# A change to a kernel

A Trainium2 kernel in raw Bass. Each change is traced through the code before it is run; then its result is given, and at the end why.

## The inputs

From the reference program:

~~~python
kernel_name = 'mk_seq_postln_d2_jaxref_r8_3ea232'
~~~

The reference program's inputs, by name, type and shape:

~~~text
L0_attn_x: float32 [4, 512, 256]
L0_attn_wq: float32 [256, 256]
L0_attn_wk: float32 [256, 64]
L0_attn_wv: float32 [256, 64]
L0_attn_wo: float32 [256, 256]
L0_attn_sink: float32 [1, 16, 1, 1]
L0_ffn_w_gate: int8 [256, 1024]
L0_ffn_w_up: int8 [256, 1024]
L0_ffn_w_down: int8 [1024, 256]
L0_ffn_s_gate: float32 [1024]
L0_ffn_s_up: float32 [1024]
L0_ffn_s_down: float32 [256]
L1_attn_w_qkv: float32 [768, 256]
L1_attn_b_qkv: float32 [768]
L1_attn_w_out: float32 [256, 256]
L1_attn_b_out: float32 [256]
L1_ffn_gate_w: float32 [16, 256]
L1_ffn_w1: bfloat16 [16, 176, 256]
L1_ffn_w2: bfloat16 [16, 256, 176]
L1_ffn_w3: bfloat16 [16, 176, 256]
L1_ffn_sw1: bfloat16 [352, 256]
L1_ffn_sw2: bfloat16 [256, 352]
L1_ffn_sw3: bfloat16 [352, 256]
~~~

## The kernel

This version passes the check below. Parts that the changes do not touch are left out, as marked.

~~~python
import numpy as np
import concourse.bass as bass
from concourse import mybir
from contextlib import ExitStack
F32, F32R, BF16 = mybir.dt.float32, mybir.dt.float32r, mybir.dt.bfloat16
I8, I32, U32 = mybir.dt.int8, mybir.dt.int32, mybir.dt.uint32
ALU = mybir.AluOpType
ACT = mybir.ActivationFunctionType
AX = mybir.AxisListType
P = 128
B, T, C = 4, 512, 256
NT, KC = T // P, C // P
H, HD = 16, 16
KVH0 = 4
HALF_WINDOW = 64
NG, GH = 4, 4
NQKV = (C + 2 * KVH0 * HD, 3 * C)
QKH = (H + KVH0, 2 * H)
INTER = 1024
NI = INTER // P
E, I = 16, 176
SHARED = 2
NE = E + SHARED
IH = I // 2
TOK = B * T
CX = C + 2
TT = B * NT
NS = (2 * TOK + E * (P - 1)) // P
EPS = 1e-5
SCALE = HD ** -0.5
MASKED = -1e30
STACK = 64
SHIFT = 3 * HD
PAIRS = H // 2
def key_tile_queries(layer, kt):
    if layer == 1:
        return kt * P, T - kt * P
    lo, hi = max(0, kt * P - HALF_WINDOW), min(T, (kt + 1) * P + HALF_WINDOW)
    return lo, hi - lo
def query_tile_keys(layer, t):
    if layer == 1:
        return 0, (t + 1) * P
    return key_tile_queries(0, t)
def unseen(layer, kt):
    if layer == 1:
        return [(kt * P, (kt + 1) * P, 0, 1)]
    q0, n = key_tile_queries(0, kt)
    middle = kt * P + HALF_WINDOW
    return [(q0, middle, q0 + HALF_WINDOW - kt * P, 1), (middle, q0 + n, 0, -1)]
PARTS = ([[(0, 0), (1, 192)], [(2, 0), (3, 256)]],
         [[(0, 0)], [(1, 0), (3, 384)], [(2, 0)]])
PART_COLS = tuple([sum(key_tile_queries(l, kt)[1] for kt, _ in part) for part in PARTS[l]] for l in (0, 1))
PROB_BUFS = 3
IDLE_HEAD, IDLE_STACK, IDLE_TAIL, IDLE_FFN = 6, 6, 4, 4
IDLE_LOAD, IDLE_IN_HEAD, IDLE_IN_STACK = 8, 2, 4
PV_LAG = 6
# ... lines 57 to 63 stand in the diff
        self.sem, self.per, self.primed, self.before = sem, per, primed, before
    def at(self, turn, n):
        return self.sem, turn * self.per + (n + self.before + self.primed)
PEELED = 7
STEPS = 8
STEP_TURNS = (NS - PEELED) // STEPS
def run_steps(eng, step):
    assert PEELED + STEPS * STEP_TURNS == NS
    def straight(q):
        step(q, q % 4, lambda stage: 0 <= q - stage < NS, lambda stage: (q - stage) // 4)
    for q in range(PEELED):
        straight(q)
    for m in range(STEP_TURNS):
        for i in range(PEELED, PEELED + STEPS):
            step(m * STEPS + i, i % 4, lambda stage: True, lambda stage: m * (STEPS // 4) + (i - stage) // 4)
    for q in range(NS, NS + 3):
        straight(q)
def rotary_tables():
    half = HD // 2
    inv = (np.float32(1.0) / np.float32(10000.0) ** (np.arange(half, dtype=np.float32) / np.float32(half))).astype(np.float32)
    f = np.arange(T, dtype=np.float32)[:, None] * inv[None, :]
    c, s = np.cos(f).astype(np.float32), np.sin(f).astype(np.float32)
    cos = np.stack([c, c], -1).reshape(T, HD)
    sin = np.stack([-s, s], -1).reshape(T, HD)
    return np.ascontiguousarray(np.concatenate([cos, sin], 1))
def build(nc, x, wqkv0, wo0, sink, w_gate, w_up, w_down, s_gate, s_up, s_down,
          wqkv1, b_qkv, wo1, b_out, gate_w, w13, w2, rotary, out):
    ctx = ExitStack()
    scope = [ctx]
    def sb(name, shape, dt=F32):
        return scope[-1].enter_context(nc.sbuf_tensor(name, shape, dt))
    def signal(name, per, primed=0):
        return Signal(ctx.enter_context(nc.semaphore(name)), per, primed)
    def staged(name, *raises):
        sem = ctx.enter_context(nc.semaphore(name))
        return [Signal(sem, sum(raises), 0, sum(raises[:i])) for i in range(len(raises))]
    xs_dram = nc.dram_tensor("slot_x", (NS * P, CX), F32, kind="Internal").ap()
    ys_dram = nc.dram_tensor("token_y", (2 * TOK + 2 * NS * P, C), F32, kind="Internal").ap()
    with ctx:
        ps = ctx.enter_context(nc.psum_tensor("ps", [P, 8, 512], F32))
        ident = sb("ident", [P, P])
        ident_r = sb("ident_r", [P, P], F32R)
        ident_b = sb("ident_b", [P, P], BF16)
# ... lines 107 to 234 left out
        HEAD_SLOT = NG + 2 - HEAD_STEPS // N1
# ... lines 236 to 244 left out
        SPLITS = ("o0", "x1", "x2", "o1")
# ... lines 246 to 248 left out
        qkv, roped, st_hi, st_lo, v_put = (staged(n, k, k) for n, k in (
            ("qkv", NT), ("roped", NT), ("st_hi", 2 * NT), ("st_lo", 2 * NT), ("v_put", NT)))
# ... lines 251 to 261 left out
        proj = staged("proj", NT, NT)
        var_done, rstd_done = (staged(n, NT, NT, NT) for n in ("var", "rstd"))
# ... lines 264 to 269 left out
        dve_step = signal("dve_step", DVE_STEPS)
# ... lines 271 to 295 left out
        def _(sp):
# ... lines 297 to 301 left out
            def batch(b, last):
                for l in (0, 1):
# ... lines 304 to 308 left out
                    if l == 0 and not last:
# ... lines 310 to 343 left out
        def _(pool):
# ... lines 345 to 439 left out
            def batch(b, last):
                def rstd_of(i):
                    for t in range(NT):
                        pool.wait_ge(*var_done[i].at(b, t + 1))
# ... lines 444 to 451 left out
                for l in (0, 1):
                    if l == 1 and last:
# ... lines 454 to 458 left out
                    for g in range(NG):
                        for p, part in enumerate(PARTS[l]):
# ... lines 461 to 471 left out
                            if l == 1 and g + 2 >= HEAD_SLOT and not last:
                                head_step(b + 1, (g + 2 - HEAD_SLOT) * N1 + p)
                    if l == 1 and last:
# ... lines 475 to 513 left out
        def _(act):
# ... lines 515 to 517 left out
            act.dma_start(sg_sb[:], s_gate).then_inc(consts_in.sem, 16)
            act.dma_start(su_sb[:], s_up).then_inc(consts_in.sem, 16)
            act.dma_start(sd_sb[:], s_down.partition_broadcast(P)).then_inc(consts_in.sem, 16)
            act.dma_start(gw_raw[:], gate_w.rearrange("(k p) e -> p k e", p=P)).then_inc(gw_in.sem, 16)
            def load_table(i, func):
                act.activation(table_out[:, i:i + 1], table_in[:], func)
            act.wait_ge(start_dve.sem, 1)
            load_table(3, ACT.Exp)
            for row in (0, 32):
                act.dma_start(bias_raw[row:row + 1, 0:3 * C], b_qkv.unsqueeze(0)).then_inc(bias_in.sem, 16)
                act.dma_start(bias_raw[row:row + 1, 3 * C:4 * C], b_out.unsqueeze(0)).then_inc(bias_in.sem, 16)
            act.wait_ge(w_in[0].sem, 16)
            act.activation(wqkv_s[0][:, 0, :, :], w_raw[0][:], ACT.Copy).then_inc(w_hi.sem, 1)
            def split_hi(b, n, t, bank0=6):
                act.wait_ge(*tr[n].at(b, t + 1))
                act.activation(xT[:, 0, :, t * P:(t + 1) * P],
                               ps[:, bank0 + t % 2, 0:C].rearrange("p (k q) -> p k q", k=KC),
                               ACT.Copy).then_inc(hi[n].sem, 1)
            def logits_out(turn):
                act.wait_ge(*logits.at(turn, 1))
                act.activation(logit_all[:, turn * NT:(turn + 1) * NT, :], ps[:, 0, 0:NT * E].rearrange("p (t e) -> p t e", e=E), ACT.Copy).then_inc(logit_kept.sem, 1)
            def head_step(b, k):
                if k < NT:
                    split_hi(b, "x0", k, bank0=0)
                if 1 <= k <= NT:
                    act.wait_ge(*qkv[0].at(b, k))
                    act.activation(qkv_tile(0, k - 1), ps[:, 2, 0:NQKV[0]], ACT.Copy).then_inc(qkv_out.sem, 1)
            def stack(b, l, t):
                act.wait_ge(*roped[l].at(b, t + 1))
                if t >= 1:
                    act.wait_ge(*q_tr[l].at(b, t))
                q = rot_tile(l, t)[:, 0:C].rearrange("p (h d) -> p h d", d=HD)
                act.activation(q_st[l][:, :, 0:2 * HD].rearrange("p h (r d) -> p h r d", r=2),
                               q.unsqueeze(2).to_broadcast([P, H, 2, HD]), ACT.Copy).then_inc(st_hi[l].sem, 1)
                if t >= 1:
                    act.wait_ge(*k_tr[l].at(b, t))
                nk = QKH[l] - H
                k = rot_tile(l, t)[:, C:C + nk * HD].rearrange("p (h d) -> p h d", d=HD)
                if l == 1:
                    kd = k_st[:, :, 0:4 * HD].rearrange("p h (r d) -> p h r d", r=2)[:, :, :, 0:HD]
                    act.activation(kd, k.unsqueeze(2).to_broadcast([P, H, 2, HD]), ACT.Copy).then_inc(st_hi[l].sem, 1)
                else:
                    kk = k_st[:, 0:2 * KVH0, :].rearrange("p (h r) s -> p h r s", r=2)
# ... lines 561 to 568 stand in the diff
                               ACT.Copy).then_inc(q_out[l].sem, 1)
                n_blk = (KVH0, PAIRS)[l]
                act.wait_ge(*k_tr[l].at(b, t + 1))
                act.activation(kT[STACK:P, 1:2 * n_blk:2, t * P:(t + 1) * P],
                               ps[STACK:P, K_BANK[l]:K_BANK[l] + 2, :].rearrange("p a (n q) -> p (a n) q", q=P)[:, 0:n_blk, :],
                               ACT.Copy).then_inc(k_odd[l].sem, 1)
            def batch(b, last):
                def norm(i, t):
                    act.wait_ge(*rstd_done[i].at(b, t + 1))
                    act.activation(x_all[:, b * NT + t, 0:C], x_all[:, b * NT + t, 0:C], ACT.Identity, bias=shift[:, t:t + 1],
                                   scale=rstd[:, t:t + 1]).then_inc(normed[i].sem, 1)
                def norm_split(i, n):
                    norm(i, 0)
                    for t in range(1, NT):
                        norm(i, t)
                        split_hi(b, n, t - 1)
                    split_hi(b, n, NT - 1)
                def attention(l):
                    n_parts = len(PARTS[l])
                    if l == 1:
                        if b == 0:
                            act.wait_ge(made.sem, MADE)
                        norm_split(1, "x2")
                        for t in range(NT):
                            act.wait_ge(*qkv[1].at(b, t + 1))
# ... lines 594 to 599 stand in the diff
                        if g >= 2:
                            act.wait_ge(*sh_row[g - 2][l].at(b, 2 * 16))
                        act.activation(shift_row[:, g % 2, :], ps[0:GH, 7, :], ACT.Copy).then_inc(sh_out[l].sem, 1)
                    def oT_copy(g):
                        act.wait_ge(*pv[l].at(b, (g + 1) * n_parts))
                        if g >= 1:
                            act.wait_ge(*o_tr[l].at(b, g))
                        act.activation(oT[:], ps[:, 6, :], ACT.Copy).then_inc(oT_out[l].sem, 1)
                    for s in range(NG + 2):
                        if l == 0 and b == 0 and s == 2:
                            act.wait_ge(w_lo.sem, 4)
                            act.wait_ge(bias_split.sem, 4)
                        if s == 1:
                            shift_out(0)
                        if l == 0 and s < 2 and b >= 1:
                            for t in (2 * s, 2 * s + 1):
                                split_hi(b - 1, "x3", t, bank0=4)
                        if l == 0 and s == NG + 1 and b >= 1:
                            logits_out(b - 1)
                        g = s - 2
                        if g < 0:
                            continue
                        for p in range(n_parts):
                            n = PART_COLS[l][p]
                            part = g * n_parts + p
                            if part >= PROB_BUFS:
                                act.wait_ge(*pv[l].at(b, part - PROB_BUFS + 1))
                            for j in range(GH):
                                i = part * GH + j
                                act.wait_ge(*scored[l].at(b, i + 1))
                                act.activation(prob[:, part % PROB_BUFS, j, 0:n], ps[:, 3 + i % 3, 0:n], ACT.Exp,
                                               scale=SCALE).then_inc(exped[l].sem, 1)
                                if p == 0 and j == SHIFT_AT - 1 and s <= NG:
                                    shift_out(s - 1)
                                if p == 1 and j == 1 and g >= 1:
                                    oT_copy(g - 1)
                            if l == 1 and s >= HEAD_SLOT and not last:
# ... lines 637 to 645 stand in the diff
                    act.wait_ge(*gated.at(b, m + 1))
                    if m >= 2:
                        act.wait_ge(*fused.at(b, m - 1))
                    act.activation(gate_sb[:, m % 2, :], ps[:, m % 2, :], ACT.Silu,
                                   scale=sg_sb[:, m:m + 1]).then_inc(silued.sem, 1)
                    if m >= 1:
                        act.wait_ge(*fused.at(b, m))
                        act.activation(fT[:, 0, m - 1, :], fuse_sb[:, (m - 1) % 2, :], ACT.Copy).then_inc(f_hi.sem, 1)
                act.wait_ge(*fused.at(b, NI))
# ... lines 655 to 664 stand in the diff
                head_step(0, k)
            act.wait_ge(made.sem, MADE_EARLY)
# ... lines 667 to 672 stand in the diff
            batch(B - 1, True)
            for t in range(NT):
                split_hi(B - 1, "x3", t, bank0=4)
            logits_out(B - 1)
            act.wait_ge(*logit_kept.at(B - 1, 1))
            act.activation(score[:], logit_all[:], ACT.Exp, scale=-1.0).then_inc(exp_l.sem, 1)
            load_table(2, ACT.Silu)
            def shared_in_hi(t):
                act.wait_ge(xg_tr.sem, t + 1)
                act.activation(xgT[:, 0, :, t % 4 * P:(t % 4 + 1) * P],
                               ps[:, (2, 7)[t % 2], 0:C].rearrange("p (k q) -> p k q", k=KC), ACT.Copy).then_inc(xg_hi.sem, 1)
            shared_in_hi(0)
            shared_in_hi(1)
            for u in range(U + 1):
                if u % 2 == 0 and u // 2 + 2 < TT:
                    shared_in_hi(u // 2 + 2)
                if u < U:
                    act.wait_ge(sh_up.sem, u + 1)
                    act.activation(act_a[:, u % 2, :], ps[:, u % 2, 0:I], ACT.Silu).then_inc(sh_silu.sem, 1)
                if u >= 1:
                    act.wait_ge(sh_htr.sem, u)
                    act.activation(hT[:, (u - 1) % 2, 0, :, :],
                                   ps[0:IH, 3 + (u - 1) % 2, 0:2 * P].rearrange("p (k q) -> p k q", k=2),
                                   ACT.Copy).then_inc(sh_hhi.sem, 1)
                if u < U:
                    if u == 0:
                        act.wait_ge(slotted.sem, 1)
                    act.activation(diag_w[:, u // 2, u % 2, :], ident[:], ACT.Copy,
                                   scale=topw_all[:, u // 2, u % 2:u % 2 + 1]).then_inc(diag_put.sem, 1)
            def scalar_step(q, r, on, before):
                if on(0):
                    act.wait_ge(xs_tr.sem, q + 1)
                    act.activation(xsT[:, r % 2, 0, :, :], ps[:, 3 + r % 2, 0:C].rearrange("p (k n) -> p k n", k=KC),
                                   ACT.Copy).then_inc(xs_hi.sem, 1)
                if on(1):
                    act.wait_ge(e_up.sem, q)
                    act.activation(act_a[:, (r - 1) % 2, :], ps[:, (r - 1) % 2, 0:I], ACT.Silu).then_inc(e_silu.sem, 1)
                if on(2):
                    act.wait_ge(e_htr.sem, q - 1)
                    act.activation(hT[:, (r - 2) % 2, 0, :, :], ps[0:IH, 5 + (r - 2) % 2, 0:2 * P].rearrange("p (k n) -> p k n", k=2),
                                   ACT.Copy).then_inc(e_hhi.sem, 1)
            run_steps(act, scalar_step)
            y_rows = ys_dram[0:2 * TOK, :].rearrange("(t p k) c -> p t k c", p=P, k=2)
# ... lines 716 to 725 left out
        def _(dve):
# ... lines 727 to 736 left out
            def split_lo(b, n, t, bank0=6):
                dve.wait_ge(*hi[n].at(b, t + 1))
                dve.tensor_tensor(out=xT[:, 1, :, t * P:(t + 1) * P],
                                  in0=ps[:, bank0 + t % 2, 0:C].rearrange("p (k q) -> p k q", k=KC),
                                  in1=xT[:, 0, :, t * P:(t + 1) * P].bitcast(F32),
                                  op=ALU.subtract).then_inc(lo[n].sem, 1)
# ... lines 743 to 772 left out
            def stack(b, l, t):
                nk = QKH[l] - H
                dve.wait_ge(*roped[l].at(b, t + 1))
                dve.wait_ge(*st_hi[l].at(b, 2 * t + 1))
                q = rot_tile(l, t)[:, 0:C].rearrange("p (h d) -> p h d", d=HD)
                dve.tensor_tensor(out=q_st[l][:, :, 2 * HD:3 * HD], in0=q, in1=q_st[l][:, :, 0:HD].bitcast(F32),
                                  op=ALU.subtract).then_inc(st_lo[l].sem, 1)
                dve.wait_ge(*st_hi[l].at(b, 2 * t + 2))
                k = rot_tile(l, t)[:, C:C + nk * HD].rearrange("p (h d) -> p h d", d=HD)
                if l == 1:
                    dve.tensor_tensor(out=k_st[:, :, HD:2 * HD], in0=k, in1=k_st[:, :, 0:HD].bitcast(F32),
                                      op=ALU.subtract).then_inc(st_lo[l].sem, 1)
                else:
                    kk = k_st[:, 0:2 * KVH0, :].rearrange("p (h r) s -> p h r s", r=2)
                    dve.tensor_tensor(out=kk[:, :, :, HD:2 * HD], in0=k.unsqueeze(2).to_broadcast([P, KVH0, 2, HD]),
                                      in1=kk[:, :, :, 0:HD].bitcast(F32), op=ALU.subtract).then_inc(st_lo[l].sem, 1)
                if t >= 1:
                    k_copy(b, l, t - 1)
            def k_copy(b, l, t):
                n_blk = (KVH0, PAIRS)[l]
                dve.wait_ge(*k_tr[l].at(b, t + 1))
                dve.tensor_copy(kT[0:STACK, 0:2 * n_blk:2, t * P:(t + 1) * P],
                                ps[0:STACK, K_BANK[l]:K_BANK[l] + 2, :].rearrange("p a (n q) -> p (a n) q", q=P)[:, 0:n_blk, :]
                                ).then_inc(k_even[l].sem, 1)
            def head_step(b, k):
                if k < NT:
                    split_lo(b, "x0", k, bank0=0)
                if k >= 2:
                    rope(b, 0, k - 2)
            def batch(b, last):
                steps = [0]
                def then(ins, carrier=False):
                    steps[0] += 1
                    ins.then_inc(dve_step.sem, 1)
                    dve.wait_ge(*dve_step.at(b, steps[0]))
                    if carrier:
                        dve.memset(carry[:, 0:1], 0.0)
                def norm(i, ready, scale):
                    for t in range(NT):
                        dve.wait_ge(*ready.at(b, t + 1))
                        y = ps[:, SUM_BANKS[i][t], 0:C]
                        if scale is not None:
                            then(dve.tensor_tensor(out=y_tmp[:, t % 2, :], in0=y, in1=scale, op=ALU.mult))
                            y = y_tmp[:, t % 2, :]
                        then(dve.tensor_tensor(out=x_tile(b, t), in0=y, in1=x_tile(b, t), op=ALU.add))
                        then(dve.bn_stats(out=stats[:, t, :], in_=x_tile(b, t)), carrier=True)
# ... lines 819 to 831 stand in the diff
                        rope(b, 1, 0)
                        for t in range(NT):
                            if t + 1 < NT:
                                rope(b, 1, t + 1)
                            stack(b, 1, t)
                        k_copy(b, 1, NT - 1)
                    def normalise(g):
                        dve.wait_ge(*o_tr[l].at(b, g + 1))
                        o4 = ps[:, 7, :].rearrange("p (t h d) -> p t h d", t=NT, d=32)
                        dve.reciprocal(rden[:], o4[:, :, :, HD]).then_inc(rden_done[l].sem, 1)
                        dve.wait_ge(*rden_done[l].at(b, g + 1))
                        dve.tensor_tensor(
                            out=o_sb[:, :, g * GH * HD:(g + 1) * GH * HD].rearrange("p t (h d) -> p t h d", d=HD),
                            in0=o4[:, :, :, 0:HD], in1=rden[:].unsqueeze(3).to_broadcast([P, NT, GH, HD]),
                            op=ALU.mult).then_inc(o_put[l].sem, 1)
                    for s in range(NG + 2):
                        if s < NG:
                            for i, (t, j) in enumerate(MAX_ITEMS[l]):
                                n = query_tile_keys(l, t)[1]
                                mh = MAX_HEADS[l][t]
                                k = s * n_items + i
                                dve.wait_ge(*raw_score[l].at(b, k + 1))
                                dve.tensor_reduce(out=negmax[:, t, s * GH + j * mh:s * GH + (j + 1) * mh],
                                                  in_=ps[:, k % 3, 0:mh * n].rearrange("p (h n) -> p h n", n=n),
                                                  axis=AX.X, op=ALU.max, negate=True).then_inc(maxed[l].sem, 1)
                        if l == 0 and s < 2 and b >= 1:
                            for t in (2 * s, 2 * s + 1):
                                split_lo(b - 1, "x3", t, bank0=4)
                        ahead = l == 1 and s >= HEAD_SLOT and not last
                        if ahead:
                            head_step(b + 1, (s - HEAD_SLOT) * N1)
                        if s >= 3:
                            normalise(s - 3)
# ... lines 865 to 872 stand in the diff
                for m in range(NI):
                    dve.wait_ge(*silued.at(b, m + 1))
                    dve.wait_ge(*upped.at(b, m + 1))
                    if m >= 2:
                        dve.wait_ge(*f_lo.at(b, m - 1))
                    dve.scalar_tensor_tensor(out=fuse_sb[:, m % 2, :], in0=ps[:, 2 + m % 2, :], scalar=su_sb[:, m:m + 1],
                                             in1=gate_sb[:, m % 2, :], op0=ALU.mult, op1=ALU.mult).then_inc(fused.sem, 1)
                norm(1, down, sd_sb[:])
                if b == 0:
                    dve.wait_ge(made.sem, MADE)
                attention(1)
                norm(2, proj[1], None)
                assert steps[0] == DVE_STEPS, steps[0]
            for k in range(HEAD_STEPS):
                head_step(0, k)
            dve.wait_ge(made.sem, MADE_EARLY)
            dve.wait_ge(start_dve.sem, 2)
            for t in range(NT):
                stack(0, 0, t)
            k_copy(0, 0, NT - 1)
            for b in range(B - 1):
                batch(b, False)
            batch(B - 1, True)
            for t in range(NT):
                split_lo(B - 1, "x3", t, bank0=4)
            n_place = [0]
            def after(ins):
                n_place[0] += 1
                ins.then_inc(place.sem, 1)
                dve.wait_ge(place.sem, n_place[0])
            dve.wait_ge(exp_l.sem, 1)
            after(dve.tensor_scalar(out=score[:], in0=score[:], scalar1=1.0, scalar2=None, op0=ALU.add))
            after(dve.reciprocal(score[:], score[:]))
            for t in range(TT):
                ins = dve.max(out=top8[:, t, :], in_=score[:, t, :])
            after(ins)
            for t in range(TT):
                ins = dve.max_index(out=idx8[:, t, :], in_max=top8[:, t, :], in_values=score[:, t, :])
            after(ins)
            dve.tensor_tensor(out=tsum[:], in0=top8[:, :, 0], in1=top8[:, :, 1], op=ALU.add)
            after(dve.tensor_copy(idxf[:], idx8[:, :, 0:2]))
            dve.reciprocal(tsum[:], tsum[:])
            for s in (0, 1):
# ... lines 916 to 1006 left out
        def _(pe):
# ... lines 1008 to 1010 left out
            def keep_clock(bank, n):
                for _ in range(n):
                    pe.matmul(ps[:, bank, :], ident_b[:], idle_b[:], start=True, stop=True)
# ... lines 1014 to 1046 left out
            def stack_tr(b, l, t):
                n_blk = (KVH0, PAIRS)[l]
                pe.wait_ge(*st_lo[l].at(b, 2 * t + 1))
                if t >= 1:
                    pe.wait_ge(*q_out[l].at(b, t))
                elif l == 0:
                    pe.wait_ge(*qkv_out.at(b, NT))
                for n in range(PAIRS):
                    ins = pe.matmul(ps[:, 2 + n // 4, (n % 4) * P:(n % 4 + 1) * P],
                                    q_st[l][:, 2 * n:2 * n + 2, :].rearrange("p h s -> p (h s)"), ident_r[:],
                                    start=True, stop=True)
                ins.then_inc(q_tr[l].sem, 1)
                pe.wait_ge(*st_lo[l].at(b, 2 * t + 2))
                if t >= 1:
                    pe.wait_ge(*k_even[l].at(b, t))
                    pe.wait_ge(*k_odd[l].at(b, t))
                for n in range(n_blk):
                    ins = pe.matmul(ps[:, K_BANK[l] + n // 4, (n % 4) * P:(n % 4 + 1) * P],
                                    k_st[:, 2 * n:2 * n + 2, :].rearrange("p h s -> p (h s)"), ident_r[:],
                                    start=True, stop=True)
                ins.then_inc(k_tr[l].sem, 1)
            def batch(b, last):
                def attention(l):
                    n_parts, n_items = len(PARTS[l]), len(MAX_ITEMS[l])
                    if l == 1:
                        split_tr(b, "x2", x_all[:, b * NT:(b + 1) * NT, :], normed[1].at(b, NT - 1), NT - 2)
                        for t in range(NT):
# ... lines 1074 to 1082 left out
                            if t == 2:
                                pe.wait_ge(*lo["x2"].at(b, NT))
                                stack_tr(b, 1, 0)
                        for t in range(1, NT):
                            stack_tr(b, 1, t)
                            if t < NT - 1:
                                pe.wait_ge(*roped[1].at(b, NT - 1))
                                keep_clock(0, IDLE_STACK)
                        keep_clock(0, IDLE_HEAD)
# ... lines 1092 to 1100 left out
                        mh = MAX_HEADS[l][t]
                        dst = ps[:, bank, 0:mh * n].rearrange("p (h n) -> p h n", n=n)
                        if l == 0:
                            m0 = k0 - (t * P - HALF_WINDOW)
                            pe.matmul(dst, ident_b[:], band[:, m0:m0 + n].unsqueeze(1).to_broadcast([P, mh, n]),
                                      start=True, stop=False, skip_group_check=True)
                        else:
                            pe.matmul(dst[:, :, n - P:n], ident_b[:], causal_q[:].unsqueeze(1).to_broadcast([P, mh, P]),
                                      start=True, stop=False, skip_group_check=True)
                        for jj in range(mh):
                            h = g * GH + j * mh + jj
                            ins = pe.matmul(dst[:, jj, :], qT[:, h // 2, t * P:(t + 1) * P], kT[:, k_block(h), k0:k0 + n],
                                            start=False, stop=True, skip_group_check=True)
                        ins.then_inc(raw_score[l].sem, 1)
                    def score_item(g, i):
                        p, j = i // GH, i % GH
                        h = g * GH + j
                        item = g * n_parts * GH + i
                        if item >= 3:
                            pe.wait_ge(*exped[l].at(b, item - 2))
                        for kt, col in PARTS[l][p]:
                            q0, n = key_tile_queries(l, kt)
                            ins = pe.matmul(ps[:, 3 + item % 3, col:col + n],
                                            kT[:, k_block(h), kt * P:(kt + 1) * P], qT[:, h // 2, q0:q0 + n], start=True, stop=True,
                                            skip_group_check=True)
                        ins.then_inc(scored[l].sem, 1)
                    def pv_part(g, p):
                        pe.wait_ge(*kept[l].at(b, g * n_parts + p + 1))
                        if p == 0 and g >= 1:
                            pe.wait_ge(*oT_out[l].at(b, g))
                        for i, (kt, off) in enumerate(PARTS[l][p]):
                            q0, n = key_tile_queries(l, kt)
                            for j in range(GH):
                                h = g * GH + j
                                ins = pe.matmul(ps[32 * j:32 * j + 32, 6, q0:q0 + n],
                                                v_aug[l][:, kt, h // 4 if l == 0 else h, :],
                                                prob[:, (g * n_parts + p) % PROB_BUFS, j, off:off + n], start=(p == 0 and i == 0),
                                                stop=(p == n_parts - 1 and i == len(PARTS[l][p]) - 1), skip_group_check=True)
                        ins.then_inc(pv[l].sem, 1)
                    def o_transposes(g):
                        pe.wait_ge(*oT_out[l].at(b, g + 1))
                        if g >= 1:
                            pe.wait_ge(*o_put[l].at(b, g))
# ... lines 1144 to 1149 stand in the diff
                    pe.wait_ge(*v_put[l].at(b, NT))
                    def shift_tr(s):
                        pe.wait_ge(*maxed[l].at(b, s * n_items))
                        if s >= 2:
                            pe.wait_ge(*sh_out[l].at(b, s - 1))
                        if s >= 4:
                            pe.wait_ge(*o_put[l].at(b, s - 3))
                        for t in range(NT):
                            ins = pe.matmul(ps[0:GH, 7, t * P:(t + 1) * P], negmax[:, t, (s - 1) * GH:s * GH], ident_r[:],
                                            start=True, stop=True)
                        ins.then_inc(sh_tr[l].sem, 1)
                    for s in range(NG + 2):
                        g = s - 2
                        if l == 0 and s == 2 and b >= 1:
                            pe.wait_ge(*lo["x3"].at(b - 1, NT))
                        if g >= 0:
                            pe.wait_ge(*sh_row[g][l].at(b, 2 * 16))
                        for i in range(max(n_items, n_parts * GH)):
                            if g >= 0 and i < n_parts * GH:
                                score_item(g, i)
                            if s < NG and i < n_items:
                                raw_item(s, i)
                            if i == SHIFT_AT and 1 <= s <= NG:
                                shift_tr(s)
                            if l == 0 and s == NG and i == n_items - 1 and b >= 1:
                                router(b - 1)
                            if l == 1 and s >= HEAD_SLOT and i % GH == GH - 1 and i // GH < n_parts and not last:
                                head_step(b + 1, (s - HEAD_SLOT) * N1 + i // GH)
                            item = g * n_parts * GH + i - PV_LAG
                            if g >= 0 and i < n_parts * GH and item >= 0 and item % GH == GH - 1:
                                pv_part(*divmod(item // GH, n_parts))
                            if g >= 1 and i == GH + 3:
                                if s <= NG:
                                    pe.wait_ge(*sh_out[l].at(b, s))
                                o_transposes(g - 1)
                        if l == 0 and s < 2 and b >= 1:
                            if s == 0:
                                pe.wait_ge(*normed[2].at(b - 1, NT))
                            for t in (2 * s, 2 * s + 1):
# ... lines 1189 to 1194 stand in the diff
                        pe.wait_ge(w_lo.sem, 4)
                        pe.wait_ge(gw_split.sem, 2)
                        pe.wait_ge(bias_split.sem, 4)
# ... lines 1198 to 1204 stand in the diff
                        bank = SUM_BANKS[2 * l][t]
# ... lines 1206 to 1218 stand in the diff
                    split_tr(b, "x1", x_all[:, b * NT:(b + 1) * NT, :], normed[0].at(b, t + 1), t)
                pe.wait_ge(w_int8.sem, 48)
                keep_clock(0, IDLE_FFN)
                pe.wait_ge(*lo["x1"].at(b, NT))
                for m in range(NI):
                    for w, bank0, sig, free in ((wg_sb, 0, gated, silued), (wu_sb, 2, upped, fused)):
                        if m >= 2:
                            pe.wait_ge(*free.at(b, m - 1))
                        for part in (0, 1):
                            for k in range(KC):
                                ins = pe.matmul(ps[:, bank0 + m % 2, :], w[:, k, m * P:(m + 1) * P], xT[:, part, k, :],
                                                start=(part + k == 0), stop=(part == 1 and k == KC - 1))
                        ins.then_inc(sig.sem, 1)
                for t in range(NT):
                    for m in range(NI):
                        if t == 0:
                            pe.wait_ge(*f_lo.at(b, m + 1))
                        for part in (0, 1):
                            ins = pe.matmul(ps[:, SUM_BANKS[1][t], 0:C], fT[:, part, m, t * P:(t + 1) * P], wd_sb[:, m, :],
                                            start=(m + part == 0), stop=(m == NI - 1 and part == 1))
                    ins.then_inc(down.sem, 1)
                    if t >= 2:
                        split_tr(b, "x2", x_all[:, b * NT:(b + 1) * NT, :], normed[1].at(b, t - 1), t - 2)
                attention(1)
            keep_clock(7, IDLE_LOAD)
            for k in range(HEAD_STEPS):
                if k == 1:
                    pe.wait_ge(w_lo.sem, 1)
                head_step(0, k)
                keep_clock(7, IDLE_IN_HEAD)
            pe.wait_ge(made.sem, MADE_EARLY)
            for t in range(NT):
                stack_tr(0, 0, t)
                keep_clock(7, IDLE_IN_STACK)
            for b in range(B - 1):
                batch(b, False)
            batch(B - 1, True)
            pe.wait_ge(*normed[2].at(B - 1, NT))
            for t in range(NT):
                x3_tr(B - 1, t)
            pe.wait_ge(*lo["x3"].at(B - 1, NT))
            router(B - 1)
            def sh_input(t):
# ... lines 1262 to 1410 left out
~~~

## The check

Each version is built for the chip and then run in the instruction-level simulator with its race detector on. The run must end, and the outputs must be finite and agree with the reference within bounds. A version can fail by a data race, a semaphore race, a deadlock, NaN or inf, wrong values, a read of memory that it has not written, or a refusal by the build. The simulator fills memory that was never written with NaN and refuses most reads of bytes that still belong to an earlier tile. The race detector takes semaphore waits and drains, with what follows from them, as order. Queue order serves between TensorE's matmuls and transposes, except in the row-tile case below; on another engine it does not order a compute instruction's write after an earlier compute instruction's read, whatever the distance. It also counts as data races, when nothing orders them, two engines on one PSUM bank and 32-partition quadrant, reads included; two matmuls from different row tiles of one tiling mode into one bank and quadrant; and two Pool instructions in which different Q7 cores both read or both write the same 16 partitions, the cores being counted from each operand's start partition. A wait on an engine's compute instruction covers its earlier compute instructions. Most reads of SBUF or PSUM bytes last written under another tensor's name are refused, padding included.

## Change 1, to the kernel above

~~~diff
--- before.py
+++ after.py
@@ -57,7 +57,7 @@
 SHIFT_AT = 2
 MAX_HEADS = tuple([min(GH, 512 // query_tile_keys(l, t)[1]) for t in range(NT)] for l in (0, 1))
 MAX_ITEMS = tuple([(t, j) for t in range(NT) for j in range(GH // MAX_HEADS[l][t])] for l in (0, 1))
-SUM_BANKS = ((0, 1, 2, 3), (4, 5, 2, 3), (0, 1, 5, 0))
+SUM_BANKS = ((0, 1, 2, 3), (4, 5, 2, 3), (0, 1, 5, 7))
 K_BANK = (4, 6)
 class Signal:
     def __init__(self, sem, per, primed=0, before=0):
@@ -561,8 +561,6 @@
                     kb = k.unsqueeze(2).to_broadcast([P, KVH0, 2, HD])
                     act.activation(kk[:, :, :, 0:HD], kb, ACT.Copy)
                     act.activation(kk[:, :, :, 2 * HD:3 * HD], kb, ACT.Copy).then_inc(st_hi[l].sem, 1)
-                if t >= 1:
-                    stack_out(b, l, t - 1)
             def stack_out(b, l, t):
                 act.wait_ge(*q_tr[l].at(b, t + 1))
                 act.activation(qT[:, :, t * P:(t + 1) * P], ps[:, 2:4, :].rearrange("p a (n q) -> p (a n) q", q=P),
@@ -594,6 +592,8 @@
                             act.activation(v_aug[1][:, t, :, 0:HD], ps[:, (1, 5)[t % 2], 0:C].rearrange("p (h d) -> p h d", d=HD),
                                            ACT.Copy).then_inc(v_put[1].sem, 1)
                             stack(b, 1, t)
+                            if t >= 1:
+                                stack_out(b, 1, t - 1)
                         stack_out(b, 1, NT - 1)
                     def shift_out(g):
                         act.wait_ge(*sh_tr[l].at(b, g + 1))
@@ -637,9 +637,23 @@
                                 head_step(b + 1, (s - HEAD_SLOT) * N1 + p)
                     if l == 0:
                         load_table(0, ACT.Silu)
+                    ahead = l == 1 and not last
+                    if ahead:
+                        stack(b + 1, 0, 0)
                     oT_copy(NG - 1)
-                    for t in range(NT):
+                    if ahead:
+                        stack_out(b + 1, 0, 0)
+                        stack(b + 1, 0, 1)
+                    for t in (0, 1):
                         split_hi(b, ("o0", "o1")[l], t)
+                    if ahead:
+                        stack_out(b + 1, 0, 1)
+                    for t in (2, 3):
+                        split_hi(b, ("o0", "o1")[l], t)
+                    if ahead:
+                        for t in (2, 3):
+                            stack(b + 1, 0, t)
+                            stack_out(b + 1, 0, t)
                 attention(0)
                 norm_split(0, "x1")
                 for m in range(NI):
@@ -655,10 +669,6 @@
                 act.activation(fT[:, 0, NI - 1, :], fuse_sb[:, (NI - 1) % 2, :], ACT.Copy).then_inc(f_hi.sem, 1)
                 load_table(1, ACT.Exp)
                 attention(1)
-                if not last:
-                    for t in range(NT):
-                        stack(b + 1, 0, t)
-                    stack_out(b + 1, 0, NT - 1)
                 for t in range(NT):
                     norm(2, t)
             for k in range(HEAD_STEPS):
@@ -667,6 +677,8 @@
             act.wait_ge(start_dve.sem, 2)
             for t in range(NT):
                 stack(0, 0, t)
+                if t >= 1:
+                    stack_out(0, 0, t - 1)
             stack_out(0, 0, NT - 1)
             for b in range(B - 1):
                 batch(b, False)
@@ -819,13 +831,13 @@
                         dve.bn_aggr(out=mv[:, t, :], in_=stats[:, t, :]).then_inc(var_done[i].sem, 1)
                         if i < 2 and t >= 2:
                             split_lo(b, ("x1", "x2")[i], t - 2)
-                        if i == 2 and not last:
-                            stack(b + 1, 0, t)
+                        if i == 2 and not last and t < 2:
+                            stack(b + 1, 0, t + 2)
+                        if i == 2 and not last and t == 2:
+                            k_copy(b + 1, 0, NT - 1)
                     if i < 2:
                         for t in (NT - 2, NT - 1):
                             split_lo(b, ("x1", "x2")[i], t)
-                    if i == 2 and not last:
-                        k_copy(b + 1, 0, NT - 1)
                 def attention(l):
                     n_parts, n_items = len(PARTS[l]), len(MAX_ITEMS[l])
                     if l == 1:
@@ -865,8 +877,15 @@
                         if ahead:
                             for p in range(1, N1):
                                 head_step(b + 1, (s - HEAD_SLOT) * N1 + p)
+                    ahead = l == 1 and not last
+                    if ahead:
+                        stack(b + 1, 0, 0)
                     normalise(NG - 1)
-                    for t in range(NT):
+                    for t in (0, 1):
+                        split_lo(b, ("o0", "o1")[l], t)
+                    if ahead:
+                        stack(b + 1, 0, 1)
+                    for t in (2, 3):
                         split_lo(b, ("o0", "o1")[l], t)
                 attention(0)
                 norm(0, proj[0], None)
@@ -1144,6 +1163,8 @@
                         for t in range(NT):
                             ins = pe.transpose(ps[:, 7, t * P:(t + 1) * P], oT[:, t * P:(t + 1) * P], ident[:])
                         ins.then_inc(o_tr[l].sem, 1)
+                    if l == 0 and b >= 1:
+                        pe.wait_ge(*var_done[2].at(b - 1, 2))
                     pe.wait_ge(*q_out[l].at(b, NT))
                     pe.wait_ge(*k_even[l].at(b, NT))
                     pe.wait_ge(*k_odd[l].at(b, NT))
@@ -1189,6 +1210,9 @@
                                 x3_tr(b - 1, t)
                     for part in range(NG * n_parts - (PV_LAG + GH - 1) // GH, NG * n_parts):
                         pv_part(*divmod(part, n_parts))
+                    ahead = l == 1 and not last
+                    if ahead:
+                        stack_tr(b + 1, 0, 0)
                     o_transposes(NG - 1)
                     name = ("o0", "o1")[l]
                     if l == 0 and b == 0:
@@ -1198,7 +1222,11 @@
                         pe.wait_ge(made.sem, MADE)
                     for t in range(NT):
                         split_tr(b, name, o_sb, o_put[l].at(b, NG), t)
+                        if ahead and t == 1:
+                            stack_tr(b + 1, 0, 1)
                     for t in range(NT):
+                        if ahead and t >= 2:
+                            stack_tr(b + 1, 0, t)
                         pe.wait_ge(*lo[name].at(b, t + 1))
                         if l == 0 and t == 0 and b >= 1:
                             pe.wait_ge(*logit_kept.at(b - 1, 1))
@@ -1206,13 +1234,9 @@
                         if bank in SUM_BANKS[2 * l][:t]:
                             pe.wait_ge(*var_done[2 * l].at(b, SUM_BANKS[2 * l].index(bank) + 1))
                         product(ps[:, bank, 0:C], t, wo_s[l], 0, C, (None, bout_r)[l]).then_inc(proj[l].sem, 1)
-                        if l == 1 and t >= 1 and not last:
-                            stack_tr(b + 1, 0, t - 1)
                         if l == 0 and t >= 2:
                             split_tr(b, "x1", x_all[:, b * NT:(b + 1) * NT, :], normed[0].at(b, t - 1), t - 2)
-                    if l == 1 and not last:
-                        keep_clock(6, IDLE_TAIL)
-                        stack_tr(b + 1, 0, NT - 1)
+                    if ahead:
                         keep_clock(6, IDLE_TAIL)
                 attention(0)
                 for t in (NT - 2, NT - 1):
~~~

### Trace

**Step 1, the hunks in order.**
- `SUM_BANKS[2]` becomes (0, 1, 5, 7); the layer 1 projection of t=3 moves from bank 0 to bank 7.
- Act `stack` loses its inner `stack_out(t-1)` (qT, kT odd blocks, `q_out`, `k_odd`).
- Act layer 1 regains that call in its loop.
- Act tail of `attention`: `stack`/`stack_out` of batch b+1, layer 0, are woven among `oT_copy(3)` and the o1 `split_hi` calls.
- The old Act block after `attention(1)` is removed.
- Act's start regains `stack_out`.
- DVE `norm(2)`: stacks t+2 for t<2, `k_copy(3)` at t=2.
- DVE tail: `stack(b+1,0,0)` before `normalise(3)`, `stack(b+1,0,1)` between split_lo pairs.
- PE: new wait `var_done[2].at(b - 1, 2)`; `stack_tr` 0 before `o_transposes(3)`, 1 after `split_tr` 1, 2 and 3 before products 2 and 3; one `keep_clock(6, …)` goes.

**Step 2, Act's moved `stack_out`.** Layer 1 now runs `stack(b, 1, t)` then `if t >= 1: stack_out(b, 1, t - 1)`, and the start does the same. That is the old instruction sequence exactly. Closed.

**Step 3, can the tail deadlock?** Values are counts within a turn. HEAD_STEPS and N1 are set in lines left out, but the old code also had all ropes and qkv copies of b+1 issued in the s loop, since its `stack` calls followed it.
- Act `stack` 0 has no q_tr or k_tr wait; it gives st_hi 1, 2. DVE `stack` 0 gives st_lo 1, 2. The last `normalise` in DVE's loop is `normalise(2)`, needing o_tr 3, which PE issues at s=5.
- PE issues parts 10 and 11, then `stack_tr` 0: st_lo 1, `qkv_out` 4, st_lo 2. All come from instructions that do not wait on it. It gives q_tr 1, k_tr 1.
- Act `oT_copy(3)` needs pv 12, issued before `stack_tr` 0. PE `o_transposes(3)` then has oT_out 4. DVE `normalise(3)` gives o_put 4.
- Act `stack_out` 0 gives q_out 1, k_odd 1; `stack` 1 needs q_tr 1, k_tr 1 and gives st_hi 3, 4.
- PE `split_tr` 0, 1 need o_put 4. Act `split_hi` 0, 1, then DVE `split_lo` 0, 1 follow. DVE `stack` 1 has st_hi 3, 4, gives st_lo 3, 4, then `k_copy` 0 gives k_even 1.
- PE `stack_tr` 1 waits st_lo 3, q_out 1, st_lo 4, k_even 1, k_odd 1: all available. Act `stack_out` 1 follows, then `split_hi` 2, 3 meet PE `split_tr` 2, 3.

No cycle to this point.

**Step 4, second half of the tail.** PE products 0 and 1 precede `stack_tr` 2, so DVE `norm(2)` at t=0 finds proj 1.
It then does `stack` 2, needing st_hi 5, 6 from Act `stack` 2 (q_tr 2, k_tr 2 exist), and `k_copy` 1 gives k_even 2. PE `stack_tr` 2 wants st_lo 5, 6, k_even 2, q_out 2, k_odd 2: met.
Act `stack_out` 2, then `stack` 3 (q_tr 3, k_tr 3).
DVE at t=1 needs proj 2, already issued; `stack` 3 and `k_copy` 2 follow. PE product 2 then `stack_tr` 3. DVE at t=2 needs proj 3, from product 2, which stands before `stack_tr` 3; then `k_copy` 3 needs k_tr 4, whose st_lo 8 and k_even 3 came at t=1. At t=3 it needs proj 4.
The chain runs out with nothing circular. `then` is not called in the new lines, so the `steps[0] == DVE_STEPS` count stays.

**Step 5, banks written by the early `stack_tr` 0: 2, 3, 4.** Are the last exponentials still reading banks 3 and 4? For layer 1, items 45, 46, 47 lie in banks 3, 4, 5. Act's st_hi for b+1 comes after every `exped` in Act's order; DVE waits st_hi before st_lo; PE waits st_lo. A wait on an engine's compute instruction covers its earlier compute instructions, so the reads are ordered, bank 5 for product 2 as well.
Bank 2 held head qkv; `qkv_out.at(b, NT)` closes it. DVE max reads of banks 0 to 2 precede its st_lo. With n_blk = 4, `K_BANK[0] + n // 4` stays at 4, so bank 5 is not touched by k work. Act reads bank 4 on partitions 64 to 127 and DVE on 0 to 63: different quadrants, which the PSUM page of the Trainium skill allows.

**Step 6, qT and kT overwritten early.** Both are shared by the layers. Could `stack_out(b+1,0,0)` overwrite operands that layer 1 scoring of batch b still reads? It waits q_tr 1 and k_tr 1, issued on PE after every `score_item` and `raw_item`, and the Trainium skill's tensor engine page says matmuls complete in program order. If the `sh_row` DMAs write rows of qT, PE's waits on `sh_row[g]` before the scores carry that order too. DVE's `k_copy` waits k_tr likewise.

**Step 7, q_st and k_st.** k_st is shared. Act's write for b+1 comes after its own `stack_out(b, 1, 3)`, which waited k_tr 4 of layer 1, after DVE's st_lo. For q_st[0], q_tr 4 of batch b was waited long before. Within b+1, `stack` t waits q_tr t and k_tr t even though `stack_out` now sits differently. Ordered.

**Step 8, bank 7 as a sum.** Writers before product 3: `o_transposes(3)` and o1 transposes 1 and 3. `normalise(3)` reads are closed by o_put 4; Act and DVE o1 reads by `lo[name].at(b, t + 1)` with t=3. The same wait covers bank 6 for `keep_clock(6, IDLE_TAIL)`.
DVE reads bank 7 at norm t=3. The next PE writer is `shift_tr(1)` of the next batch, which waits `maxed`, behind `norm(2)` on DVE. In the last batch, PE waits `normed[2]` at NT before `x3_tr`, which follows rstd over all var_done. Later use of bank 7 is behind that.

**Step 9, next batch's early start.** q_out 4 and k_even 4 are now reached before norm t=3, so does `raw_item` hit a sum bank? It uses k % 3, banks 0, 1, 2. Sums 0 and 1 are read at t=0, 1, and `var_done[2].at(b - 1, 2)` waits both. Bank 2's q data is closed by `q_out` NT. Bank 5 is first rewritten by `x3_tr` at s=0, after `normed[2]` NT. Dropping the bank 0 reuse wait is covered, since the list no longer repeats.
That new wait itself needs proj 2 only, so it cannot block.

**Step 10, remaining.** The inner lines of `split_tr`, `product` and Pool's rope are left out and unchanged; Pool gains no wait. No new name or operand form appears. The last batch has `ahead` false everywhere, and its split order is the old one.

**Step 11, weighing.** No fault was found. The riskiest new access is `stack_tr(b+1,0,0)` into banks 3 and 4 directly after the last PV, closed by `pe.wait_ge(*st_lo[l].at(b, 2 * t + 1))`; next is the next batch's raw score into banks 0 and 1, closed by the added `var_done` wait. What risk remains lies in unseen Pool or split lines. The forecast is a pass.

Verdict before the run: it passes the check (chance of passing: 89 in 100).

### Result

The version passed the check. It also gave the right result on a Trainium2 chip.

## Why change 1 passed

A near version failed with a data race:

~~~text
PsumBankConflict: PSUM bank conflict (core 0): PE WRITE(ps) and the earlier DVE READ(ps) both use PSUM bank 0, partitions 0-31, and nothing orders them: the earlier instruction is DVE instruction #256 and engine PE is only synchronized with DVE instructions through #255.
Prior Instruction I-4236 : DVE TensorTensor wait:S[proj]>=8 out=[dt.float32@x_all_set+774:[[4128, 128], [1, 256]]] in=[dt.float32@ps_set:[[4096, 128], [1, 256]], dt.float32@x_all_set+774:[[4128, 128], [1, 256]]] op=AluOpType.add  update:S[dve_step]++1
[cut]
~~~

From that version to this one:

~~~diff
--- before.py
+++ after.py
@@ -58,5 +58,5 @@
 MAX_HEADS = tuple([min(GH, 512 // query_tile_keys(l, t)[1]) for t in range(NT)] for l in (0, 1))
 MAX_ITEMS = tuple([(t, j) for t in range(NT) for j in range(GH // MAX_HEADS[l][t])] for l in (0, 1))
-SUM_BANKS = ((0, 1, 2, 3), (4, 5, 2, 3), (0, 1, 5, 0))
+SUM_BANKS = ((0, 1, 2, 3), (4, 5, 2, 3), (0, 1, 5, 7))
 K_BANK = (4, 6)
 class Signal:
@@ -1164,4 +1164,6 @@
                             ins = pe.transpose(ps[:, 7, t * P:(t + 1) * P], oT[:, t * P:(t + 1) * P], ident[:])
                         ins.then_inc(o_tr[l].sem, 1)
+                    if l == 0 and b >= 1:
+                        pe.wait_ge(*var_done[2].at(b - 1, 2))
                     pe.wait_ge(*q_out[l].at(b, NT))
                     pe.wait_ge(*k_even[l].at(b, NT))
~~~

The weak place is the moved `k_copy(b + 1, 0, NT - 1)`. It ran after all four `norm(2)` tiles, so PE's `pe.wait_ge(*k_even[l].at(b, NT))` covered every sum read. It now runs at t=2, so that wait says nothing about the t=3 read.

The near version kept `SUM_BANKS` ending in `(0, 1, 5, 0)`. Its message shows a DVE add with `wait:S[proj]>=8`: in batch 0 that is layer 1's fourth product. The offset 774 is 3 × 258, tile 3 of `x_all`. That add reads bank 0. The PE write is likely the first layer 0 `raw_item` of the next batch (`k % 3` is 0); the message does not print it. PE was ordered only through DVE #255, the instruction just before; likely that is the moved `k_copy`.

Here `(0, 1, 5, 7)` puts the fourth sum in bank 7. Its next PE writer in a following batch is `shift_tr(1)`, behind `pe.wait_ge(*maxed[l].at(b, s * n_items))`, which DVE raises after all of `norm(2)`. The added `var_done[2].at(b - 1, 2)` orders the reads of banks 0 and 1; by the code `k_even` NT orders them too. The new bank without the new wait was not run. The bank and quadrant rule stands in the check and on the PSUM page.

The trace in hindsight. The forecast was right. Steps 8 and 9 decided it: Step 9 saw that "k_even 4 are now reached before norm t=3", and Step 8 followed bank 7 to `maxed`. The recounts hold: items 45 to 47 in banks 3 to 5, parts 10 and 11 left after the loop, `o_tr` 3 at s=5. One sentence is too strong: Step 9 says that the new wait "needs proj 2 only", but `norm(2)` issues `stack(b + 1, 0, 2)` at t=0, before the second `var_done`, so the `st_hi` and `k_tr` waits in it must pass too; Step 4 shows that they do, and the conclusion stands. The `var_done` wait named in Steps 9 and 11 is not the only protection of banks 0 and 1: `k_even` NT, raised at t=2, also follows those reads. The pass settles the deadlock walk of Steps 3 and 4 and, for the simulator, the doubts over the left-out `split_tr`, `product` and Pool lines; the chip gave the right result as well.

To carry over. When an instruction whose semaphore also covers earlier reads on its engine is moved ahead of some of them, list the reads that fall out of that wait and, for each PSUM bank, find which wait now precedes the next writer.
